# A change to a kernel

A Trainium2 kernel in Tile for eight cores. Each change is traced through the code before it is run; then its result is given, and at the end why.

## The inputs

From the reference program:

~~~python
kernel_name = 'mk_seq_preln_d1_jaxref_r4_8b9ab8'
~~~

The reference program's inputs, by name, type and shape, before any split over the cores:

~~~text
L0_attn_x: bfloat16 [2, 1024, 512]
L0_attn_Wq: bfloat16 [512, 64]
L0_attn_Wk: bfloat16 [512, 64]
L0_attn_Wv: bfloat16 [512, 128]
L0_attn_Wo: bfloat16 [128, 512]
L0_attn_Wb: bfloat16 [512, 64]
L0_attn_bb: bfloat16 [64]
L0_attn_Wd: bfloat16 [512, 64]
L0_attn_bd: bfloat16 [64]
L0_ffn_w1: bfloat16 [1408, 512]
L0_ffn_w2: bfloat16 [1408, 512]
L0_ffn_w3: bfloat16 [512, 1408]
~~~

## The kernel

This version passes the check below.

~~~python
import numpy as np
import ml_dtypes
from concourse import mybir
import concourse.bass as bass
from concourse.libnrt import PhysicalAddress, get_dma_mask_from_physical, logical_to_physical_core_id
A = mybir.AluOpType
F = mybir.ActivationFunctionType
ET = mybir.EngineType
BF = mybir.dt.bfloat16
F32 = mybir.dt.float32
F16 = mybir.dt.float16
I16 = mybir.dt.int16
U16 = mybir.dt.uint16
ALL8 = ("core_a", "core_b", "hbm")
EPS_LN = 1e-5
EPS_Q = 1e-8
NW = 1408 * 512
LEV = [64, 32, 16, 8, 4]
NLEV = len(LEV)
NCOL = 9
def input_shard_spec():
    return {
        "L0_attn_x": ("core_a", ("core_b", "hbm"), None),
        "L0_ffn_w1": (ALL8, None),
        "L0_ffn_w2": (ALL8, None),
        "L0_ffn_w3": (ALL8, None),
    }
def _tables():
    C = 128
    r = np.arange(C)[:, None]
    t = np.arange(C)[None, :]
    M = np.zeros((C, NCOL + 1, C), np.float32)
    M[:, 0] = -1.0 * (r <= t)
    for i, b in enumerate(LEV):
        mid = t // (2 * b) * 2 * b + b
        M[:, 1 + i] = -1.0 * np.where(t < mid, (r > t) & (r < mid), (r >= mid) & (r <= t))
    for j in range(3):
        M[:, 6 + j] = -1.0 * ((r <= t) & (r > 4 * (t // 4) + j))
    M[:, 9] = -1.0 * (r > t)
    mask = np.zeros((C, 3, C), np.float32)
    s = np.arange(C)[:, None]
    mask[:, 0] = (s // 4 == t // 4) & (s <= t)
    for i, b in ((1, 4), (2, 8)):
        mask[:, i] = (s // (2 * b) == t // (2 * b)) & (s % (2 * b) < b) & (t % (2 * b) >= b)
    return M.reshape(C, -1), mask.reshape(C, -1)
def kernel(tc, ins, outs):
    nc = tc.nc
    out = outs[0]
    G8 = [list(range(8))]
    x = ins["L0_attn_x"]
    M_np, mask_np = _tables()
    mt_d = nc.inline_tensor(M_np.astype(np.float16), name="mt")
    mk_d = nc.inline_tensor(mask_np.astype(np.float16), name="mk")
    id_d = nc.inline_tensor(np.eye(128, dtype=np.float32).astype(ml_dtypes.bfloat16), name="ident")
    cm_np = np.zeros((8, 128, 5), np.float32)
    for c in range(8):
        m = [1.0 if j < c % 4 else 0.0 for j in range(3)]
        cm_np[c, :] = [1 - m[1], 1 - m[2], m[0], m[1], m[2]]
    cm_d = nc.inline_tensor(cm_np, name="coremask")
    v, s, pe, gp, sy = nc.vector, nc.scalar, nc.tensor, nc.gpsimd, nc.sync
    with tc.sbuf_pool(name="sb", bufs=1) as sb, tc.psum_pool(name="ps", bufs=1) as ps:
        def T(shape, dt, name):
            return sb.tile(shape, dt, name=name)
        def P(tag, shape=None, dt=F32, name=None):
            return ps.tile(shape or [128, 512], dt, name=name or tag, tag=tag)
        MP = [(0, 4), (4, 8), (8, 11)]
        KP = [(0, 6), (6, 11)]
        gall = T([128, 8, 4], F32, "gall")
        sall = T([128, 8, 130], BF, "sall")
        w12all = [T([128, 8, (b - a) * 128], BF, f"w12all{i}") for i, (a, b) in enumerate(MP)]
        w3all = [T([128, 8, (b - a) * 64], BF, f"w3all{i}") for i, (a, b) in enumerate(KP)]
        land = [T([128, 8, 512], BF, "land0"), T([128, 8, 256], BF, "land1"), T([128, 8, 256], BF, "land2")]
        shared = [gall, sall] + w12all + w3all + land
        with tc.collective(replica_groups=G8, shared_outs=[t[:] for t in shared], sems=13) as cc, \
                tc.manual_schedule(engines={ET.PE, ET.Activation, ET.DVE, ET.SP}):
            sem = iter(cc.sems)
            def bcast(dst, src):
                h = next(sem)
                inc = cc.remote_dma_broadcast_einops(dst[:], src, remote_sem=h, repeat="R p f -> S p R f")
                cc.wait_inc(h, inc, acquire=[dst[:]])
            s.preload_act_table_set("natural_log_exp_and_others")
            x_sb = T([128, 2, 512], BF, "x_sb")
            W3 = T([128, 3, 4, 64], BF, "W3")
            Wv = T([128, 4, 128], BF, "Wv")
            Wq = T([128, 4, 64], BF, "Wq")
            stage = T([128, 4, 64], BF, "stage_wb")
            v4 = lambda nm: ins[nm][:, :].rearrange("(p a) k -> p a k", a=4)
            w12 = [T([88, 2, 512], BF, f"w{i}s") for i in (1, 2)]
            w3s = T([64, 1408], BF, "w3s")
            Mt = T([128, 1280], F16, "Mt")
            mk = T([128, 384], F16, "mk")
            wo = T([128, 512], BF, "wo")
            cm = T([128, 5], F32, "cm")
            ident = T([128, 128], BF, "ident_sb")
            brow = T([1, 128], BF, "brow")
            bst = T([1, 64], BF, "bst")
            sy.dma_start(out=x_sb[:, 0, :], in_=x[0, 0:128, :])
            sy.dma_start(out=stage[:], in_=v4("L0_attn_Wb"))
            sy.dma_start(out=x_sb[:, 1, :], in_=x[0, 128:256, :])
            sy.dma_start(out=W3[:, 1], in_=v4("L0_attn_Wd"))
            sy.dma_start(out=W3[:, 2], in_=v4("L0_attn_Wk"))
            for i, nm in enumerate(("L0_ffn_w1", "L0_ffn_w2")):
                sy.dma_start(out=w12[i][:], in_=ins[nm][:, :].rearrange("(j p) d -> p j d", j=2))
            sy.dma_start(out=Wv[:], in_=v4("L0_attn_Wv"))
            sy.dma_start(out=w3s[:], in_=ins["L0_ffn_w3"][:, :])
            sy.dma_start(out=Mt[:], in_=mt_d[:, :])
            sy.dma_start(out=Wq[:], in_=v4("L0_attn_Wq"))
            sy.dma_start(out=wo[:], in_=ins["L0_attn_Wo"][:, :])
            pid_sp = sy.partition_id()
            sy.dma_start(out=cm[:], in_=cm_d[bass.ds(pid_sp, 1), :, :].rearrange("o p f -> (o p) f"))
            gp.dma_start(out=ident[:], in_=id_d[:, :])
            gp.dma_start(out=bst[:], in_=ins["L0_attn_bb"][:].rearrange("(o k) -> o k", o=1))
            gp.dma_start(out=brow[:, 64:128], in_=ins["L0_attn_bd"][:].rearrange("(o k) -> o k", o=1))
            ones = T([128, 128], BF, "ones")
            gp.memset(ones[:], 1.0)
            onesf = T([128, 128], F32, "onesf")
            gp.memset(onesf[:], 1.0)
            neg = T([128, 128], F16, "neg")
            gp.memset(neg[:], -1.0)
            gp.tensor_scalar(out=brow[:, 0:64], in0=bst[:], scalar1=-1.0, scalar2=None, op0=A.mult)
            gp.dma_start(out=mk[:], in_=mk_d[:, :])
            kz = T([128, 516], BF, "kz")
            gp.memset(kz[:], 0.0)
            tl = T([128, 2], F32, "tl")
            gp.memset(tl[:], 1.0)
            dmy = T([128, 128], BF, "dmy")
            v.memset(dmy[:], 0.0)
            epst = T([128, 1], F32, "epst")
            v.memset(epst[:], EPS_LN)
            gpart = T([128, 4], F32, "gpart")
            v.memset(gpart[:], 0.0)
            s_send = T([128, 130], BF, "s_send")
            v.memset(s_send[:, 128:130], 0.0)
            pid_v = v.partition_id()
            base_v = (pid_v // 4) * 4
            s.activation(W3[:, 0], stage[:], F.Copy, scale=-1.0)
            def fill(dst, n):
                for _ in range(n):
                    pe.matmul(dst[:, 0:128], lhsT=dmy[:], rhs=dmy[:], start=True, stop=True)
            fill(P("b4", name="DM"), 37)
            def stats(src, tag):
                st = T([128, 6], F32, "st" + tag)
                v.bn_stats(st[:], src)
                mv = T([128, 2], F32, "mv" + tag)
                return lambda: (v.bn_aggr(mv[:], st[:]), mv)[1]
            def rstd(mv, tag):
                lv = T([128, 1], F32, "lv" + tag)
                s.activation(lv[:], mv[:, 1:2], F.Ln, bias=epst[:])
                rs = T([128, 1], F32, "rs" + tag)
                s.activation(rs[:], lv[:], F.Exp, scale=-0.5)
                return rs
            xT = T([128, 4, 256], BF, "xT")
            hx = T([128, 2, 512], BF, "hx")
            tpx = [P("b3", [128, 4, 128], BF, "tpx0"), P("b7", [128, 4, 128], BF, "tpx1")]
            TM = [P(f"b{c}", name=f"TM{c}") for c in range(2)]
            KM = P("b4", name="KM")
            V = P("b2", name="V")
            def xpose(c):
                for a in range(4):
                    pe.transpose(tpx[c][:, a, :], hx[:, c, :].rearrange("p (d a) -> p a d", a=4)[:, a, :], ident[:])
            def proj(c):
                cs = slice(c * 128, (c + 1) * 128)
                for a in range(4):
                    pe.matmul(TM[c][:, 0:192], lhsT=xT[:, a, cs], rhs=W3[:, :, a, :], start=(a == 0), stop=False)
                pe.matmul(TM[c][:, 0:128], lhsT=ones[0:1, :], rhs=brow[:, :], start=False, stop=True)
            def projv(c):
                cs = slice(c * 128, (c + 1) * 128)
                for a in range(4):
                    pe.matmul(V[:, c * 128:(c + 1) * 128], lhsT=xT[:, a, cs], rhs=Wv[:, a, :], start=(a == 0), stop=(a == 3))
            def projk(c, g, w, bias):
                cs = slice(c * 128, (c + 1) * 128)
                o = KM[c * 64:(c + 1) * 64, g * 128:(g + 1) * 128]
                for a in range(4):
                    pe.matmul(o, lhsT=w[:, a, :], rhs=xT[:, a, cs], start=(a == 0), stop=(a == 3 and not bias))
                if bias:
                    pe.matmul(o, lhsT=brow[:, 64:128], rhs=ones[0:1, :], start=False, stop=True)
            def apply(dst, src, mv, rs):
                v.tensor_scalar(out=dst, in0=src, scalar1=mv[:, 0:1], scalar2=rs[:], op0=A.subtract, op1=A.mult)
            ab = T([88, 2, 1024], BF, "ab")
            ab3 = T([64, 1408], BF, "ab3")
            def absw(dst, src):
                v.tensor_scalar(out=dst.bitcast(U16), in0=src.bitcast(U16), scalar1=0x7FFF, scalar2=None, op0=A.bitwise_and)
            raw12 = T([128, 1408], BF, "raw12")
            raw3 = T([128, 11, 64], BF, "raw3")
            tpw = {}
            def wpose(i):
                if i < 2:
                    tp = tpw[i] = P(f"b{6 - i}", [128, 4, 176], BF, f"tpw{i}")
                    for k in range(4):
                        for j in range(2):
                            pe.transpose(tp[:, k, j * 88:(j + 1) * 88], w12[i][:, j, k * 128:(k + 1) * 128], ident[0:88, 0:88])
                else:
                    tp = tpw[2] = P("b4", [128, 11, 64], BF, "tpw3")
                    for m in range(11):
                        pe.transpose(tp[:, m, :], w3s[:, m:1408:11], ident[0:64, 0:64])
            def wevac(i, p, f):
                a, b = MP[p]
                o = raw12[:, a * 128:b * 128].rearrange("p (q m w k) -> p w k q m", q=16, w=2, k=4)[:, i]
                f(o, tpw[i][:].rearrange("p k (q m) -> p k q m", m=11)[:, :, :, a:b])
            e = T([128, 2, 128], F32, "e")
            u = T([128, 2, 128], F32, "u")
            l = T([128, 2, 128], F32, "l")
            L = T([128, 2, 64], F16, "L")
            Lf = L[:].rearrange("p c k -> p (c k)")
            dtm = T([128, 2, 64], F32, "dtm")
            dk = T([128, 2, 64], F32, "dk")
            vsb = T([128, 2, 128], BF, "vsb")
            ek = T([128, 128], F32, "ek")
            uk = T([128, 128], F32, "uk")
            lk = T([128, 128], F32, "lk")
            def sp_u(dst, src):
                v.tensor_scalar(out=dst, in0=src, scalar1=1e18, scalar2=1.0, op0=A.min, op1=A.add)
            def sp_L(c):
                v.scalar_tensor_tensor(out=L[:, c], in0=TM[c][:, 0:64], scalar=6.0e4, in1=l[:, c, 0:64], op0=A.min, op1=A.max)
            def sp_d(c):
                v.tensor_tensor(out=dtm[:, c], in0=TM[c][:, 64:128], in1=l[:, c, 64:128], op=A.max)
            f0 = stats(x_sb[:, 0], "a0")
            mv0 = f0()
            f1 = stats(x_sb[:, 1], "a1")
            rs0 = rstd(mv0, "a0")
            mv1 = f1()
            rs1 = rstd(mv1, "a1")
            apply(hx[:, 0], x_sb[:, 0], mv0, rs0)
            xpose(0)
            wpose(0)
            apply(hx[:, 1], x_sb[:, 1], mv1, rs1)
            xpose(1)
            absw(ab[:, 0], w12[0][:].rearrange("p j d -> p (j d)"))
            s.copy(xT[:, :, 0:128], tpx[0][:])
            absw(ab[:, 1], w12[1][:].rearrange("p j d -> p (j d)"))
            v.tensor_copy(xT[:, :, 128:256], tpx[1][:])
            fill(TM[0], 2)
            proj(0)
            proj(1)
            for p in range(3):
                wevac(0, p, s.copy)
            absw(ab3[:], w3s[:])
            s.activation(e[:, 0], TM[0][:, 0:128], F.Exp)
            projv(0)
            projv(1)
            sp_u(u[:, 0], e[:, 0])
            s.activation(l[:, 0], u[:, 0], F.Ln)
            GP = P("b3", name="GP")
            for i in range(2):
                for k in range(8):
                    pe.matmul(GP[:, i:i + 1], lhsT=ab[:, i, k * 128:(k + 1) * 128], rhs=ones[0:88, 0:1], start=(k == 0), stop=(k == 7))
            for k in range(11):
                pe.matmul(GP[:, 2:3], lhsT=ab3[:, k * 128:(k + 1) * 128], rhs=ones[0:64, 0:1], start=(k == 0), stop=(k == 10))
            s.activation(e[:, 1], TM[1][:, 0:128], F.Exp)
            sp_L(0)
            for c in range(2):
                projk(c, 2, W3[:, 1], True)
            sp_u(u[:, 1], e[:, 1])
            s.copy(vsb[:], V[:, 0:256].rearrange("p (c d) -> p c d", c=2))
            s.activation(l[:, 1], u[:, 1], F.Ln)
            sp_d(0)
            v.tensor_copy(gpart[:, 0:3], GP[:, 0:3])
            bcast(gall, gpart[:])
            sp_L(1)
            v.tensor_tensor(out=dk[:, 0], in0=TM[0][:, 128:192], in1=dtm[:, 0], op=A.mult)
            sfx = Mt[:, 1152:1280]
            SU = P("b7", name="SU")
            pe.matmul(SU[:, 0:64], lhsT=sfx, rhs=L[:, 0, :], start=True, stop=False)
            pe.matmul(SU[:, 0:64], lhsT=neg[:], rhs=L[:, 1, :], start=False, stop=True)
            pe.matmul(SU[:, 64:128], lhsT=sfx, rhs=L[:, 1, :], start=True, stop=True)
            pe.matmul(SU[:, 128:192], lhsT=sfx, rhs=L[:, 0, :], start=True, stop=True)
            for h in range(2):
                hs = slice(h * 64, h * 64 + 64)
                pe.matmul(SU[hs, 192:193], lhsT=L[:, 0, :], rhs=neg[:, 0:1], start=True, stop=False)
                pe.matmul(SU[hs, 192:193], lhsT=L[:, 1, :], rhs=neg[:, 0:1], start=False, stop=True)
            pe.matmul(SU[64:128, 193:194], lhsT=L[:, 0, :], rhs=neg[:, 0:1], start=True, stop=True)
            sp_d(1)
            for g, w in ((1, W3[:, 2]), (0, Wq)):
                for c in range(2):
                    projk(c, g, w, False)
            v.tensor_tensor(out=dk[:, 1], in0=TM[1][:, 128:192], in1=dtm[:, 1], op=A.mult)
            es = T([128, 192], F32, "es")
            s.activation(es[:], SU[:, 0:192], F.Exp)
            s.activation(s_send[:, 128:129], SU[:, 192:193], F.Exp)
            s.activation(tl[64:128, 0:1], SU[64:128, 193:194], F.Exp)
            DA = P("b5", name="DA")
            pe.matmul(DA[:], lhsT=Lf, rhs=Mt[:, 512:1024], start=True, stop=True)
            s.activation(ek[:], KM[:, 256:384], F.Exp)
            ks = T([128, 192], BF, "ks")
            v.tensor_tensor(out=ks[:, 0:128], in0=es[:, 0:128], in1=dk[:].rearrange("p c k -> p (c k)"), op=A.mult)
            v.tensor_tensor(out=ks[:, 128:192], in0=es[:, 128:192], in1=dk[:, 0], op=A.mult)
            sp_u(uk[:], ek[:])
            ST = P("b3", name="ST")
            for h in range(2):
                hs = slice(h * 64, h * 64 + 64)
                for c in range(2):
                    pe.matmul(ST[hs, 0:128], lhsT=ks[:, c * 64:(c + 1) * 64], rhs=vsb[:, c, :], start=(c == 0), stop=(c == 1))
            pe.matmul(ST[64:128, 128:256], lhsT=ks[:, 128:192], rhs=vsb[:, 0, :], start=True, stop=True)
            E = T([128, NCOL, 128], BF, "E")
            Ef = E[:].rearrange("p n t -> p (n t)")
            s.activation(Ef[:, 512:1024], DA[:], F.Exp)
            s.activation(lk[:], uk[:], F.Ln)
            v.tensor_copy(s_send[:, 0:128], ST[:, 0:128])
            bcast(sall, s_send[:])
            D2 = P("b2", name="D2")
            pe.matmul(D2[:, 0:128], lhsT=Lf, rhs=Mt[:, 1024:1152], start=True, stop=True)
            wpose(1)
            DB = P("b7", name="DB")
            pe.matmul(DB[:], lhsT=Lf, rhs=Mt[:, 0:512], start=True, stop=True)
            qb = T([128, 128], BF, "qb")
            v.tensor_copy(qb[:], KM[:, 0:128])
            dkm = T([128, 128], F32, "dkm")
            v.tensor_tensor(out=dkm[:], in0=KM[:, 256:384], in1=lk[:], op=A.max)
            s.activation(Ef[:, 1024:1152], D2[:, 0:128], F.Exp)
            dkb = T([128, 128], BF, "dkb")
            s.activation(Ef[:, 0:512], DB[:], F.Exp)
            for p in range(3):
                wevac(1, p, s.copy)
            S0 = T([128, 128], BF, "S0")
            s.copy(S0[64:128], ST[64:128, 128:256])
            v.tensor_tensor(out=dkb[:], in0=KM[:, 128:256], in1=dkm[:], op=A.mult)
            GA = P("b3", name="GA")[:, 0:32]
            pe.matmul(GA, lhsT=onesf[:], rhs=gall[:].rearrange("p r f -> p (r f)"), start=True, stop=True)
            SC, OT, Y = {}, {}, {}
            for c in range(2):
                SC[c] = P(f"b{c}", name=f"SC{c}")
            Q = T([128, NCOL, 128], BF, "Q")
            K = T([128, NLEV, 128], BF, "K")
            def qmul(a, b):
                v.tensor_tensor(out=Q[:, a:b], in0=E[:, a:b], in1=qb[:].unsqueeze(1).to_broadcast([128, b - a, 128]), op=A.mult)
            def kmul(a, b):
                v.tensor_tensor(out=K[:, a:b], in0=E[:, 1 + a:1 + b], in1=dkb[:].unsqueeze(1).to_broadcast([128, b - a, 128]), op=A.mult)
            qmul(4, 9)
            v.tensor_copy(kz[:].rearrange("p (j s) -> p j s", s=129)[:, :, 0:128:4], dkb[:].rearrange("p (t j) -> p j t", j=4))
            kmul(3, 5)
            v.memset(SC[0][:, 384:512], 0.0)
            gam = T([128, 4], F32, "gam")
            v.tensor_reduce(out=gam[:], in_=GA.rearrange("p (r f) -> p f r", r=8), axis=mybir.AxisListType.X, op=A.add)
            inv = T([128, 4], F32, "inv")
            qmul(0, 4)
            v.tensor_scalar(out=inv[:], in0=gam[:], scalar1=1.0 / NW, scalar2=EPS_Q, op0=A.mult, op1=A.add)
            kmul(0, 3)
            v.reciprocal(inv[:], inv[:])
            q12 = T([128, 176, 2, 4], I16, "q12")
            q3 = T([128, 704], I16, "q3")
            s12 = T([128, 1408], BF, "s12")
            s3 = T([128, 704], BF, "s3")
            r12 = raw12[:].rearrange("p (i w k) -> p i w k", w=2, k=4)
            q12f = q12[:].rearrange("p i w k -> p (i w k)")
            def quant(p0, p1):
                a, b = MP[p0][0] * 16, MP[p1 - 1][1] * 16
                for w in range(2):
                    v.tensor_scalar(out=q12[:, a:b, w, :], in0=r12[:, a:b, w, :], scalar1=inv[:, w:w + 1], scalar2=1.0, op0=A.mult, op1=A.min)
                v.tensor_scalar(out=s12[:, 8 * a:8 * b], in0=q12f[:, 8 * a:8 * b], scalar1=-1.0, scalar2=None, op0=A.max)
                for i in range(p0, p1):
                    bcast(w12all[i], s12[:, MP[i][0] * 128:MP[i][1] * 128])
            quant(0, 1)
            wpose(2)
            am = T([128, 2, 512], BF, "am")
            def score_a(c):
                rows = slice(c * 64, (c + 1) * 64)
                S = SC[c]
                for j in range(4):
                    rhs = qb[rows, :] if j == 3 else Q[rows, 6 + j, :]
                    pe.matmul(S[:, 0:128], lhsT=kz[rows, j * 128:(j + 1) * 128], rhs=rhs, start=(j == 0), stop=(j == 3))
                for i, li in ((1, 4), (2, 3)):
                    pe.matmul(S[:, i * 128:(i + 1) * 128], lhsT=K[rows, li, :], rhs=Q[rows, 1 + li, :], start=True, stop=True)
            def score_b(c):
                rows = slice(c * 64, (c + 1) * 64)
                S = SC[c]
                for li in range(3):
                    b = LEV[li]
                    for p0 in range(0, 128, 2 * b):
                        pe.matmul(S[p0:p0 + b, 384 + p0 + b:384 + p0 + 2 * b], lhsT=K[rows, li, p0:p0 + b], rhs=Q[rows, 1 + li, p0 + b:p0 + 2 * b], start=True, stop=True)
            def attend(c, lo, hi):
                o = OT[c][:, 0:128]
                for i in range(lo, hi):
                    pe.matmul(o, lhsT=vsb[:, c, :], rhs=am[:, c, i * 128:(i + 1) * 128], start=(i == 0), stop=False)
            Qw = T([128, 2, 128], BF, "Qw")
            Qc = T([128, 3, 128], BF, "Qc")
            def incoming(c):
                rows = slice(c * 64, (c + 1) * 64)
                o = OT[c][:, 0:128]
                for j in (2, 1, 0):
                    rhs = Qc[rows, 2] if j == 2 else Qw[rows, j]
                    pe.matmul(o, lhsT=Sl[rows, j, :], rhs=rhs, start=False, stop=(j == 0))
            oT = T([128, 256], BF, "oT")
            def wo_mm(c):
                pe.matmul(Y[c][:], lhsT=oT[:, c * 128:(c + 1) * 128], rhs=wo[:], start=False, stop=True)
            cp = T([128, 3], F32, "cp")
            v.tensor_scalar(out=cp[:], in0=cm[:, 2:5], scalar1=tl[:, 0:1], scalar2=None, op0=A.mult)
            fill(SC[0], 8)
            score_a(0)
            score_b(0)
            for j in range(3):
                s.activation(Qc[:, j], Q[:, 0], F.Copy, scale=cp[:, j:j + 1])
            v.memset(SC[1][:, 384:512], 0.0)
            v.tensor_tensor(out=am[:, 0, 0:384], in0=SC[0][:, 0:384], in1=mk[:], op=A.mult)
            s.copy(am[:, 0, 384:512], SC[0][:, 384:512])
            s.copy(raw3[:], tpw[2][:])
            OT[0] = P("b2", name="OT0")
            score_a(1)
            score_b(1)
            Y[0] = P("b5", name="Y0")
            pe.matmul(Y[0][:], lhsT=ident[:], rhs=x_sb[:, 0, :], start=True, stop=False)
            attend(0, 0, 4)
            tt = T([128, 2], F32, "tt")
            v.tensor_tensor(out=tt[:], in0=sall[:, bass.ds(base_v + 1, 2), 128], in1=cm[:, 0:2], op=A.max)
            Sl = T([128, 3, 128], BF, "Sl")
            v.tensor_copy(Sl[:], sall[:, bass.ds(base_v, 3), 0:128])
            v.tensor_scalar(out=Qw[:, 1], in0=Qc[:, 1], scalar1=tt[:, 1:2], scalar2=None, op0=A.mult)
            v.tensor_scalar(out=Qw[:, 0], in0=Qc[:, 0], scalar1=tt[:, 0:1], scalar2=tt[:, 1:2], op0=A.mult, op1=A.mult)
            incoming(0)
            s.copy(oT[:, 0:128], OT[0][:, 0:128])
            wo_mm(0)
            v.tensor_tensor(out=am[:, 1, 0:384], in0=SC[1][:, 0:384], in1=mk[:], op=A.mult)
            s.copy(am[:, 1, 384:512], SC[1][:, 384:512])
            OT[1] = P("b4", name="OT1")
            Y[1] = P("b6", name="Y1")
            pe.matmul(Y[1][:], lhsT=ident[:], rhs=x_sb[:, 1, :], start=True, stop=False)
            attend(1, 0, 4)
            pe.matmul(OT[1][:, 0:128], lhsT=S0[64:128], rhs=Q[64:128, 0, :], start=False, stop=False)
            incoming(1)
            ysb = T([128, 2, 512], F32, "ysb")
            f0 = stats(Y[0][:], "b0")
            mv0 = f0()
            s.copy(ysb[:, 0], Y[0][:])
            rs0 = rstd(mv0, "b0")
            v.tensor_copy(oT[:, 128:256], OT[1][:, 0:128])
            wo_mm(1)
            hy = T([128, 2, 512], BF, "hy")
            x2T = T([128, 2, 4, 128], BF, "x2T")
            tpy = [P("b3", [128, 4, 128], BF, "tpy0"), P("b7", [128, 4, 128], BF, "tpy1")]
            def ypose(c):
                for a in range(4):
                    pe.transpose(tpy[c][:, a, :], hy[:, c, a * 128:(a + 1) * 128], ident[:])
            quant(1, 3)
            for h in range(2):
                hs = slice(h * 256, h * 256 + 256)
                apply(hy[:, 0, hs], ysb[:, 0, hs], mv0, rs0)
            ypose(0)
            f1 = stats(Y[1][:], "b1")
            v.tensor_copy(x2T[:, 0], tpy[0][:])
            mv1 = f1()
            s.copy(ysb[:, 1], Y[1][:])
            rs1 = rstd(mv1, "b1")
            s.preload_act_table_set("sigmoid_and_others")
            apply(hy[:, 1], ysb[:, 1], mv1, rs1)
            v.tensor_scalar(out=q3[:], in0=raw3[:].rearrange("p m h -> p (m h)"), scalar1=inv[:, 2:3], scalar2=1.0, op0=A.mult, op1=A.min)
            v.tensor_scalar(out=s3[:], in0=q3[:], scalar1=-1.0, scalar2=None, op0=A.max)
            for i in range(len(KP)):
                bcast(w3all[i], s3[:, KP[i][0] * 64:KP[i][1] * 64])
            hid = T([128, 2, 11, 128], BF, "hid")
            GR = [(0, 2), (2, 4), (4, 6), (6, 8), (8, 10), (10, 11)]
            XB = [0, 2, 5, 1]
            xn = [0]
            def up(c, g):
                m0, m1 = GR[g]
                n = m1 - m0
                X = P(f"b{XB[xn[0] % 4]}", [128, 2, 2, 128], F32, f"X{c}_{g}")
                xn[0] += 1
                for w in range(2):
                    for m in range(m0, m1):
                        pi = [i for i, (a, b) in enumerate(MP) if a <= m < b][0]
                        st8 = (MP[pi][1] - MP[pi][0]) * 8
                        wv = w12all[pi][:].rearrange("p r f -> p (r f)").rearrange("p (c s) -> p s c", s=st8)
                        for k in range(4):
                            pe.matmul(X[:, w, m - m0, :], lhsT=wv[:, (m - MP[pi][0]) * 8 + w * 4 + k, :], rhs=x2T[:, c, k, :], start=(k == 0), stop=(k == 3))
                sg = sb.tile([128, 2, 128], F32, name="sg", tag="sg", bufs=3)
                s.activation(sg[:, 0:n], X[:, 0, 0:n], F.Sigmoid)
                v.tensor_tensor(out=hid[:, c, m0:m1, :], in0=X[:, 1, 0:n], in1=sg[:, 0:n], op=A.mult)
            def down(c, d0, d1):
                for m in range(11):
                    pi = [i for i, (a, b) in enumerate(KP) if a <= m < b][0]
                    wv = w3all[pi][:].rearrange("p r (m d) -> p m r d", d=64)
                    pe.matmul(Z[c][:, d0 * 64:d1 * 64], lhsT=hid[:, c, m, :], rhs=wv[:, m - KP[pi][0], d0:d1], start=(m == 0), stop=(m == 10))
            def settle(c, d0, d1):
                v.tensor_tensor(out=zsb[:, c, d0:d1], in0=Z[c][:, d0:d1], in1=ysb[:, c, d0:d1], op=A.add)
            zsb = T([128, 2, 512], BF, "zsb")
            Z = {}
            for g in range(2):
                up(0, g)
            ypose(1)
            s.copy(x2T[:, 1], tpy[1][:])
            for g in range(2, 6):
                up(0, g)
            for g in range(2):
                up(1, g)
            Z[0] = P("b3", name="Z0")
            down(0, 0, 8)
            settle(0, 0, 512)
            for g in range(2, 6):
                up(1, g)
            Z[1] = P("b7", name="Z1")
            for h in range(2):
                down(1, 4 * h, 4 * h + 4)
                settle(1, h * 256, h * 256 + 256)
            psem = list(sem)[:6]
            ov = out[:, :, :].rearrange("b t d -> (b t) d").rearrange("(r c p) d -> c p r d", c=2, p=128)
            pieces = [(0, 0, 512), (1, 0, 256), (1, 256, 512)]
            for arm in tc.SwitchCoreId([ET.Pool, ET.SP], n=128):
                r = arm.logical % 8
                phys = [logical_to_physical_core_id(arm.logical - r + q, arm.node_id_4, trn_type="TRN2") for q in range(8)]
                masks = [get_dma_mask_from_physical(p, phys[0]) for p in phys]
                pa = PhysicalAddress.from_phys(phys[0], node_id=arm.node_id_4)
                for i, (c, d0, d1) in enumerate(pieces):
                    if r:
                        cc.remote_dma(land[i][:, r, :], zsb[:, c, d0:d1], remote_sem=psem[2 * i + (r >= 4)], pid=pa.pnc, routing_id=pa.rid, dma_engine_mask=masks[r])
                    else:
                        sy.dma_start(out=ov[c][:, 0, d0:d1], in_=zsb[:, c, d0:d1])
                        for h, (a, b) in enumerate(((1, 4), (4, 8))):
                            cc.wait_inc(psem[2 * i + h], sum(bin(masks[q]).count("1") for q in range(a, b)), acquire=[land[i][:, a:b]])
                            sy.dma_start(out=ov[c][:, a:b, d0:d1], in_=land[i][:, a:b])
~~~

## The check

Each version is built for the chip and then run in the instruction-level simulator with its race detector on. The run must end, and the outputs must be finite and agree with the reference within bounds. A version can fail by a data race, a semaphore race, a deadlock, NaN or inf, wrong values, a read of memory that it has not written, or a refusal by the build. The simulator fills memory that was never written with NaN and refuses most reads of bytes that still belong to an earlier tile. Tile gives a tile its slot at its first write; tiles of one tag take their slots in the order in which the code first writes them, while other ready work may be reordered; a deadlock over slots is found when the kernel is built. The race detector takes semaphore waits and drains, with what follows from them, as order. Queue order serves between TensorE's matmuls and transposes, except in the row-tile case below; on another engine it does not order a compute instruction's write after an earlier compute instruction's read, whatever the distance. It also counts as data races, when nothing orders them, two engines on one PSUM bank and 32-partition quadrant, reads included; two matmuls from different row tiles of one tiling mode into one bank and quadrant; and two Pool instructions in which different Q7 cores both read or both write the same 16 partitions, the cores being counted from each operand's start partition. A wait on an engine's compute instruction covers its earlier compute instructions. Most reads of SBUF or PSUM bytes last written under another tensor's name are refused, padding included.

## Change 1, to the kernel above

~~~diff
--- before.py
+++ after.py
@@ -92,8 +92,10 @@
             wo = T([128, 512], BF, "wo")
             cm = T([128, 5], F32, "cm")
             ident = T([128, 128], BF, "ident_sb")
-            brow = T([1, 128], BF, "brow")
+            brow = T([128, 128], BF, "brow")
             bst = T([1, 64], BF, "bst")
+            bdc = T([128, 1], BF, "bdc")
+            top = T([128, 128], BF, "top")
             sy.dma_start(out=x_sb[:, 0, :], in_=x[0, 0:128, :])
             sy.dma_start(out=stage[:], in_=v4("L0_attn_Wb"))
             sy.dma_start(out=x_sb[:, 1, :], in_=x[0, 128:256, :])
@@ -110,15 +112,22 @@
             sy.dma_start(out=cm[:], in_=cm_d[bass.ds(pid_sp, 1), :, :].rearrange("o p f -> (o p) f"))
             gp.dma_start(out=ident[:], in_=id_d[:, :])
             gp.dma_start(out=bst[:], in_=ins["L0_attn_bb"][:].rearrange("(o k) -> o k", o=1))
-            gp.dma_start(out=brow[:, 64:128], in_=ins["L0_attn_bd"][:].rearrange("(o k) -> o k", o=1))
+            gp.memset(brow[:], 0.0)
+            gp.dma_start(out=brow[0:1, 64:128], in_=ins["L0_attn_bd"][:].rearrange("(o k) -> o k", o=1))
+            gp.memset(top[:], 0.0)
+            gp.memset(top[0:1, :], 1.0)
             ones = T([128, 128], BF, "ones")
             gp.memset(ones[:], 1.0)
             onesf = T([128, 128], F32, "onesf")
             gp.memset(onesf[:], 1.0)
             neg = T([128, 128], F16, "neg")
             gp.memset(neg[:], -1.0)
-            gp.tensor_scalar(out=brow[:, 0:64], in0=bst[:], scalar1=-1.0, scalar2=None, op0=A.mult)
+            gp.tensor_scalar(out=brow[0:1, 0:64], in0=bst[:], scalar1=-1.0, scalar2=None, op0=A.mult)
             gp.dma_start(out=mk[:], in_=mk_d[:, :])
+            for c in range(2):
+                gp.dma_start(out=bdc[c * 64:(c + 1) * 64, :], in_=ins["L0_attn_bd"][:].rearrange("(k o) -> k o", o=1))
+            bdf = T([128, 1], F32, "bdf")
+            gp.tensor_copy(bdf[:], bdc[:])
             kz = T([128, 516], BF, "kz")
             gp.memset(kz[:], 0.0)
             tl = T([128, 2], F32, "tl")
@@ -162,18 +171,16 @@
                 cs = slice(c * 128, (c + 1) * 128)
                 for a in range(4):
                     pe.matmul(TM[c][:, 0:192], lhsT=xT[:, a, cs], rhs=W3[:, :, a, :], start=(a == 0), stop=False)
-                pe.matmul(TM[c][:, 0:128], lhsT=ones[0:1, :], rhs=brow[:, :], start=False, stop=True)
+                pe.matmul(TM[c][:, 0:128], lhsT=top[:], rhs=brow[:], start=False, stop=True)
             def projv(c):
                 cs = slice(c * 128, (c + 1) * 128)
                 for a in range(4):
                     pe.matmul(V[:, c * 128:(c + 1) * 128], lhsT=xT[:, a, cs], rhs=Wv[:, a, :], start=(a == 0), stop=(a == 3))
-            def projk(c, g, w, bias):
+            def projk(c, g, w):
                 cs = slice(c * 128, (c + 1) * 128)
                 o = KM[c * 64:(c + 1) * 64, g * 128:(g + 1) * 128]
                 for a in range(4):
-                    pe.matmul(o, lhsT=w[:, a, :], rhs=xT[:, a, cs], start=(a == 0), stop=(a == 3 and not bias))
-                if bias:
-                    pe.matmul(o, lhsT=brow[:, 64:128], rhs=ones[0:1, :], start=False, stop=True)
+                    pe.matmul(o, lhsT=w[:, a, :], rhs=xT[:, a, cs], start=(a == 0), stop=(a == 3))
             def apply(dst, src, mv, rs):
                 v.tensor_scalar(out=dst, in0=src, scalar1=mv[:, 0:1], scalar2=rs[:], op0=A.subtract, op1=A.mult)
             ab = T([88, 2, 1024], BF, "ab")
@@ -228,97 +235,106 @@
             absw(ab[:, 0], w12[0][:].rearrange("p j d -> p (j d)"))
             s.copy(xT[:, :, 0:128], tpx[0][:])
             absw(ab[:, 1], w12[1][:].rearrange("p j d -> p (j d)"))
+            wpose(1)
             v.tensor_copy(xT[:, :, 128:256], tpx[1][:])
-            fill(TM[0], 2)
             proj(0)
             proj(1)
             for p in range(3):
                 wevac(0, p, s.copy)
             absw(ab3[:], w3s[:])
             s.activation(e[:, 0], TM[0][:, 0:128], F.Exp)
+            wevac(1, 0, s.copy)
             projv(0)
             projv(1)
             sp_u(u[:, 0], e[:, 0])
             s.activation(l[:, 0], u[:, 0], F.Ln)
+            for c in range(2):
+                projk(c, 2, W3[:, 1])
+            s.activation(e[:, 1], TM[1][:, 0:128], F.Exp)
+            sp_L(0)
             GP = P("b3", name="GP")
             for i in range(2):
                 for k in range(8):
                     pe.matmul(GP[:, i:i + 1], lhsT=ab[:, i, k * 128:(k + 1) * 128], rhs=ones[0:88, 0:1], start=(k == 0), stop=(k == 7))
             for k in range(11):
                 pe.matmul(GP[:, 2:3], lhsT=ab3[:, k * 128:(k + 1) * 128], rhs=ones[0:64, 0:1], start=(k == 0), stop=(k == 10))
-            s.activation(e[:, 1], TM[1][:, 0:128], F.Exp)
-            sp_L(0)
-            for c in range(2):
-                projk(c, 2, W3[:, 1], True)
             sp_u(u[:, 1], e[:, 1])
+            s.activation(l[:, 1], u[:, 1], F.Ln)
             s.copy(vsb[:], V[:, 0:256].rearrange("p (c d) -> p c d", c=2))
-            s.activation(l[:, 1], u[:, 1], F.Ln)
             sp_d(0)
+            sp_L(1)
+            s.activation(ek[:], KM[:, 256:384], F.Exp, bias=bdf[:])
+            v.tensor_tensor(out=dk[:, 0], in0=TM[0][:, 128:192], in1=dtm[:, 0], op=A.mult)
+            sp_u(uk[:], ek[:])
             v.tensor_copy(gpart[:, 0:3], GP[:, 0:3])
             bcast(gall, gpart[:])
-            sp_L(1)
-            v.tensor_tensor(out=dk[:, 0], in0=TM[0][:, 128:192], in1=dtm[:, 0], op=A.mult)
+            sp_d(1)
+            s.activation(lk[:], uk[:], F.Ln)
             sfx = Mt[:, 1152:1280]
             SU = P("b7", name="SU")
+            pe.matmul(SU[:, 64:128], lhsT=sfx, rhs=L[:, 1, :], start=True, stop=True)
+            pe.matmul(SU[:, 128:192], lhsT=sfx, rhs=L[:, 0, :], start=True, stop=True)
             pe.matmul(SU[:, 0:64], lhsT=sfx, rhs=L[:, 0, :], start=True, stop=False)
             pe.matmul(SU[:, 0:64], lhsT=neg[:], rhs=L[:, 1, :], start=False, stop=True)
-            pe.matmul(SU[:, 64:128], lhsT=sfx, rhs=L[:, 1, :], start=True, stop=True)
-            pe.matmul(SU[:, 128:192], lhsT=sfx, rhs=L[:, 0, :], start=True, stop=True)
             for h in range(2):
                 hs = slice(h * 64, h * 64 + 64)
                 pe.matmul(SU[hs, 192:193], lhsT=L[:, 0, :], rhs=neg[:, 0:1], start=True, stop=False)
                 pe.matmul(SU[hs, 192:193], lhsT=L[:, 1, :], rhs=neg[:, 0:1], start=False, stop=True)
             pe.matmul(SU[64:128, 193:194], lhsT=L[:, 0, :], rhs=neg[:, 0:1], start=True, stop=True)
-            sp_d(1)
-            for g, w in ((1, W3[:, 2]), (0, Wq)):
-                for c in range(2):
-                    projk(c, g, w, False)
             v.tensor_tensor(out=dk[:, 1], in0=TM[1][:, 128:192], in1=dtm[:, 1], op=A.mult)
+            DA = P("b5", name="DA")
+            pe.matmul(DA[:], lhsT=Lf, rhs=Mt[:, 512:1024], start=True, stop=True)
             es = T([128, 192], F32, "es")
             s.activation(es[:], SU[:, 0:192], F.Exp)
             s.activation(s_send[:, 128:129], SU[:, 192:193], F.Exp)
             s.activation(tl[64:128, 0:1], SU[64:128, 193:194], F.Exp)
-            DA = P("b5", name="DA")
-            pe.matmul(DA[:], lhsT=Lf, rhs=Mt[:, 512:1024], start=True, stop=True)
-            s.activation(ek[:], KM[:, 256:384], F.Exp)
+            for c in range(2):
+                projk(c, 1, W3[:, 2])
             ks = T([128, 192], BF, "ks")
             v.tensor_tensor(out=ks[:, 0:128], in0=es[:, 0:128], in1=dk[:].rearrange("p c k -> p (c k)"), op=A.mult)
             v.tensor_tensor(out=ks[:, 128:192], in0=es[:, 128:192], in1=dk[:, 0], op=A.mult)
-            sp_u(uk[:], ek[:])
+            dkm = T([128, 128], F32, "dkm")
+            dkb = T([128, 128], BF, "dkb")
+            v.scalar_tensor_tensor(out=dkm[:], in0=KM[:, 256:384], scalar=bdf[:], in1=lk[:], op0=A.add, op1=A.max)
+            E = T([128, NCOL, 128], BF, "E")
+            Ef = E[:].rearrange("p n t -> p (n t)")
+            s.activation(Ef[:, 512:1024], DA[:], F.Exp)
             ST = P("b3", name="ST")
             for h in range(2):
                 hs = slice(h * 64, h * 64 + 64)
                 for c in range(2):
                     pe.matmul(ST[hs, 0:128], lhsT=ks[:, c * 64:(c + 1) * 64], rhs=vsb[:, c, :], start=(c == 0), stop=(c == 1))
             pe.matmul(ST[64:128, 128:256], lhsT=ks[:, 128:192], rhs=vsb[:, 0, :], start=True, stop=True)
-            E = T([128, NCOL, 128], BF, "E")
-            Ef = E[:].rearrange("p n t -> p (n t)")
-            s.activation(Ef[:, 512:1024], DA[:], F.Exp)
-            s.activation(lk[:], uk[:], F.Ln)
+            for c in range(2):
+                projk(c, 0, Wq)
+            D2 = P("b2", name="D2")
+            pe.matmul(D2[:, 0:128], lhsT=Lf, rhs=Mt[:, 1024:1152], start=True, stop=True)
+            GA = P("b7", name="GA")[:, 0:32]
+            pe.matmul(GA, lhsT=onesf[:], rhs=gall[:].rearrange("p r f -> p (r f)"), start=True, stop=True)
+            DB = P("b0", name="DB")
+            pe.matmul(DB[:], lhsT=Lf, rhs=Mt[:, 0:512], start=True, stop=True)
+            v.tensor_tensor(out=dkb[:], in0=KM[:, 128:256], in1=dkm[:], op=A.mult)
             v.tensor_copy(s_send[:, 0:128], ST[:, 0:128])
             bcast(sall, s_send[:])
-            D2 = P("b2", name="D2")
-            pe.matmul(D2[:, 0:128], lhsT=Lf, rhs=Mt[:, 1024:1152], start=True, stop=True)
-            wpose(1)
-            DB = P("b7", name="DB")
-            pe.matmul(DB[:], lhsT=Lf, rhs=Mt[:, 0:512], start=True, stop=True)
+            wevac(1, 1, s.copy)
+            wevac(1, 2, s.copy)
+            v.tensor_copy(kz[:].rearrange("p (j s) -> p j s", s=129)[:, :, 0:128:4], dkb[:].rearrange("p (t j) -> p j t", j=4))
             qb = T([128, 128], BF, "qb")
-            v.tensor_copy(qb[:], KM[:, 0:128])
-            dkm = T([128, 128], F32, "dkm")
-            v.tensor_tensor(out=dkm[:], in0=KM[:, 256:384], in1=lk[:], op=A.max)
+            s.copy(qb[:], KM[:, 0:128])
             s.activation(Ef[:, 1024:1152], D2[:, 0:128], F.Exp)
-            dkb = T([128, 128], BF, "dkb")
             s.activation(Ef[:, 0:512], DB[:], F.Exp)
-            for p in range(3):
-                wevac(1, p, s.copy)
             S0 = T([128, 128], BF, "S0")
             s.copy(S0[64:128], ST[64:128, 128:256])
-            v.tensor_tensor(out=dkb[:], in0=KM[:, 128:256], in1=dkm[:], op=A.mult)
-            GA = P("b3", name="GA")[:, 0:32]
-            pe.matmul(GA, lhsT=onesf[:], rhs=gall[:].rearrange("p r f -> p (r f)"), start=True, stop=True)
+            gam = T([128, 4], F32, "gam")
+            inv = T([128, 4], F32, "inv")
+            v.tensor_reduce(out=gam[:], in_=GA.rearrange("p (r f) -> p f r", r=8), axis=mybir.AxisListType.X, op=A.add)
+            cp = T([128, 3], F32, "cp")
+            v.tensor_scalar(out=cp[:], in0=cm[:, 2:5], scalar1=tl[:, 0:1], scalar2=None, op0=A.mult)
+            v.tensor_scalar(out=inv[:], in0=gam[:], scalar1=1.0 / NW, scalar2=EPS_Q, op0=A.mult, op1=A.add)
+            v.reciprocal(inv[:], inv[:])
             SC, OT, Y = {}, {}, {}
             for c in range(2):
-                SC[c] = P(f"b{c}", name=f"SC{c}")
+                SC[c] = P("b1" if c else "b5", name=f"SC{c}")
             Q = T([128, NCOL, 128], BF, "Q")
             K = T([128, NLEV, 128], BF, "K")
             def qmul(a, b):
@@ -326,16 +342,7 @@
             def kmul(a, b):
                 v.tensor_tensor(out=K[:, a:b], in0=E[:, 1 + a:1 + b], in1=dkb[:].unsqueeze(1).to_broadcast([128, b - a, 128]), op=A.mult)
             qmul(4, 9)
-            v.tensor_copy(kz[:].rearrange("p (j s) -> p j s", s=129)[:, :, 0:128:4], dkb[:].rearrange("p (t j) -> p j t", j=4))
             kmul(3, 5)
-            v.memset(SC[0][:, 384:512], 0.0)
-            gam = T([128, 4], F32, "gam")
-            v.tensor_reduce(out=gam[:], in_=GA.rearrange("p (r f) -> p f r", r=8), axis=mybir.AxisListType.X, op=A.add)
-            inv = T([128, 4], F32, "inv")
-            qmul(0, 4)
-            v.tensor_scalar(out=inv[:], in0=gam[:], scalar1=1.0 / NW, scalar2=EPS_Q, op0=A.mult, op1=A.add)
-            kmul(0, 3)
-            v.reciprocal(inv[:], inv[:])
             q12 = T([128, 176, 2, 4], I16, "q12")
             q3 = T([128, 704], I16, "q3")
             s12 = T([128, 1408], BF, "s12")
@@ -349,8 +356,9 @@
                 v.tensor_scalar(out=s12[:, 8 * a:8 * b], in0=q12f[:, 8 * a:8 * b], scalar1=-1.0, scalar2=None, op0=A.max)
                 for i in range(p0, p1):
                     bcast(w12all[i], s12[:, MP[i][0] * 128:MP[i][1] * 128])
+            qmul(0, 4)
+            kmul(0, 3)
             quant(0, 1)
-            wpose(2)
             am = T([128, 2, 512], BF, "am")
             def score_a(c):
                 rows = slice(c * 64, (c + 1) * 64)
@@ -382,34 +390,34 @@
             oT = T([128, 256], BF, "oT")
             def wo_mm(c):
                 pe.matmul(Y[c][:], lhsT=oT[:, c * 128:(c + 1) * 128], rhs=wo[:], start=False, stop=True)
-            cp = T([128, 3], F32, "cp")
-            v.tensor_scalar(out=cp[:], in0=cm[:, 2:5], scalar1=tl[:, 0:1], scalar2=None, op0=A.mult)
-            fill(SC[0], 8)
+            for c in range(2):
+                fill(SC[c][:, 384:512], 1)
             score_a(0)
             score_b(0)
             for j in range(3):
                 s.activation(Qc[:, j], Q[:, 0], F.Copy, scale=cp[:, j:j + 1])
-            v.memset(SC[1][:, 384:512], 0.0)
+            wpose(2)
             v.tensor_tensor(out=am[:, 0, 0:384], in0=SC[0][:, 0:384], in1=mk[:], op=A.mult)
             s.copy(am[:, 0, 384:512], SC[0][:, 384:512])
-            s.copy(raw3[:], tpw[2][:])
             OT[0] = P("b2", name="OT0")
+            attend(0, 0, 4)
             score_a(1)
             score_b(1)
-            Y[0] = P("b5", name="Y0")
-            pe.matmul(Y[0][:], lhsT=ident[:], rhs=x_sb[:, 0, :], start=True, stop=False)
-            attend(0, 0, 4)
             tt = T([128, 2], F32, "tt")
             v.tensor_tensor(out=tt[:], in0=sall[:, bass.ds(base_v + 1, 2), 128], in1=cm[:, 0:2], op=A.max)
             Sl = T([128, 3, 128], BF, "Sl")
             v.tensor_copy(Sl[:], sall[:, bass.ds(base_v, 3), 0:128])
             v.tensor_scalar(out=Qw[:, 1], in0=Qc[:, 1], scalar1=tt[:, 1:2], scalar2=None, op0=A.mult)
             v.tensor_scalar(out=Qw[:, 0], in0=Qc[:, 0], scalar1=tt[:, 0:1], scalar2=tt[:, 1:2], op0=A.mult, op1=A.mult)
+            Y[0] = P("b0", name="Y0")
+            pe.matmul(Y[0][:], lhsT=ident[:], rhs=x_sb[:, 0, :], start=True, stop=False)
             incoming(0)
             s.copy(oT[:, 0:128], OT[0][:, 0:128])
             wo_mm(0)
             v.tensor_tensor(out=am[:, 1, 0:384], in0=SC[1][:, 0:384], in1=mk[:], op=A.mult)
             s.copy(am[:, 1, 384:512], SC[1][:, 384:512])
+            s.copy(raw3[:], tpw[2][:])
+            quant(1, 3)
             OT[1] = P("b4", name="OT1")
             Y[1] = P("b6", name="Y1")
             pe.matmul(Y[1][:], lhsT=ident[:], rhs=x_sb[:, 1, :], start=True, stop=False)
@@ -419,26 +427,26 @@
             ysb = T([128, 2, 512], F32, "ysb")
             f0 = stats(Y[0][:], "b0")
             mv0 = f0()
+            s.copy(oT[:, 128:256], OT[1][:, 0:128])
             s.copy(ysb[:, 0], Y[0][:])
             rs0 = rstd(mv0, "b0")
-            v.tensor_copy(oT[:, 128:256], OT[1][:, 0:128])
             wo_mm(1)
+            f1 = stats(Y[1][:], "b1")
             hy = T([128, 2, 512], BF, "hy")
             x2T = T([128, 2, 4, 128], BF, "x2T")
             tpy = [P("b3", [128, 4, 128], BF, "tpy0"), P("b7", [128, 4, 128], BF, "tpy1")]
             def ypose(c):
                 for a in range(4):
                     pe.transpose(tpy[c][:, a, :], hy[:, c, a * 128:(a + 1) * 128], ident[:])
-            quant(1, 3)
+            fill(P("b5", name="DM2"), 24)
             for h in range(2):
                 hs = slice(h * 256, h * 256 + 256)
                 apply(hy[:, 0, hs], ysb[:, 0, hs], mv0, rs0)
             ypose(0)
-            f1 = stats(Y[1][:], "b1")
-            v.tensor_copy(x2T[:, 0], tpy[0][:])
             mv1 = f1()
             s.copy(ysb[:, 1], Y[1][:])
             rs1 = rstd(mv1, "b1")
+            v.tensor_copy(x2T[:, 0], tpy[0][:])
             s.preload_act_table_set("sigmoid_and_others")
             apply(hy[:, 1], ysb[:, 1], mv1, rs1)
             v.tensor_scalar(out=q3[:], in0=raw3[:].rearrange("p m h -> p (m h)"), scalar1=inv[:, 2:3], scalar2=1.0, op0=A.mult, op1=A.min)
@@ -447,7 +455,7 @@
                 bcast(w3all[i], s3[:, KP[i][0] * 64:KP[i][1] * 64])
             hid = T([128, 2, 11, 128], BF, "hid")
             GR = [(0, 2), (2, 4), (4, 6), (6, 8), (8, 10), (10, 11)]
-            XB = [0, 2, 5, 1]
+            XB = [5, 2, 1, 0]
             xn = [0]
             def up(c, g):
                 m0, m1 = GR[g]
~~~

### Trace

1. The hunks, in order.
   - `brow` grows from [1,128] to [128,128]; new `bdc` [128,1] and `top` [128,128].
   - Pool zeroes `brow` and `top`, sets row 0 of `top` to one, and loads `bd` into `brow[0:1, 64:128]` and, twice, into `bdc`. It then copies `bdc` to fp32 `bdf`.
   - `proj` takes `top` and the whole `brow` as operands; `projk` loses its bias matmul.
   - `wpose(1)` (tag b5) moves up behind `absw(ab[:, 1], ...)`; `fill(TM[0], 2)` goes; `wevac(1, 0, s.copy)` moves up.
   - `projk(c, 2, ...)`, GP, `ek`, `uk`, `lk` and `sp_d(1)` are reordered; `ek` gets `bias=bdf[:]`.
   - `DA` (b5) moves a few lines up; `dkm` becomes a `scalar_tensor_tensor`; `GA` goes to b7, `DB` to b0; `wevac(1, 1)` and `wevac(1, 2)` come after the `sall` broadcast; `qb` goes to ScalarE.
   - `SC[0]` goes from b0 to b5, the memsets of SC become zero matmuls, and `wpose(2)` moves after `score_b(0)`.
   - `Y[0]` goes to b0, `quant(1, 3)` comes earlier, `DM2` is added on b5, and `XB` becomes `[5, 2, 1, 0]`.

2. `brow` and `top`. Who writes the bytes that `proj` reads? `gp.memset(brow[:], 0.0)` covers all 128 rows, then the DMA writes row 0 columns 64..127 and `gp.tensor_scalar` writes row 0 columns 0..63 from `bst`. `top` is zero except row 0. The product `top.T @ brow` is row 0 of `brow` on every output row, the same as the old `ones[0:1, :]` product. The overlapping writes are made under one tile name, so they are tracked accesses, and Pool is not among the manually scheduled engines. Both Pool writes of `top` start at partition 0, so one core keeps the same 16 partitions. Closed.

3. `bdc` and `bdf`. Two DMAs fill partitions 0..63 and 64..127 before `gp.tensor_copy(bdf[:], bdc[:])`. In KM, partition c*64+k carries feature k, so a per-partition bias of `bd[k]` is what the dropped matmul added. Both users of the raw sum receive it: `ek` through `bias=bdf[:]`, `dkm` through `scalar=bdf[:]` with `op0=A.add`. The Trainium skill gives ACTIVATE a [128,1] pointer bias and VectorE a [P,1] scalar, so both operands are legal. In `dkm` only `KM` lies in PSUM, so there is one PSUM tensor input. Closed.

4. Tag b5, which holds one buffer. Its tiles in first-write order are now:
   - `tpw1`, from `wpose(1)`, since `tp = tpw[i] = P(f"b{6 - i}", ...)` gives b5 at i = 1;
   - `DA = P("b5", name="DA")`;
   - `SC[0]`, `DM2`, then some X tiles.
   
   Before the change the order was `DA`, `tpw1`, `Y0`, with the Exp of `DA` ahead of every read of `tpw1`.

5. When does `tpw1` give up b5? Its readers are the three `wevac(1, p, s.copy)`. For p = 0, (a, b) = (0, 4): the line stands after `s.activation(e[:, 0], ...)`, early. For p = 1, columns 4..7 of each 11, and p = 2, columns 8..10, the lines are
   `wevac(1, 1, s.copy)`
   `wevac(1, 2, s.copy)`
   and they stand after `bcast(sall, s_send[:])`. The slot can be handed on only after the p = 2 copy has run.

6. Question: does ScalarE reach those copies without needing `DA`? The context names PE, Activation, DVE and SP in `tc.manual_schedule(engines=...)`, so the ScalarE order is the written order. Between `wevac(1, 0)` and `wevac(1, 1)` that order is: `l[:,0]`, `e[:,1]`, `l[:,1]`, `vsb`, `ek`, `lk`, `es`, the `s_send` Exp, the `tl` Exp, then
   `s.activation(Ef[:, 512:1024], DA[:], F.Exp)`
   and only then the two copies. So ScalarE stops at the Exp until `DA` has been computed.

7. The other side. On TensorE the line is `pe.matmul(DA[:], lhsT=Lf, rhs=Mt[:, 512:1024], ...)`, the first write of `DA`, and so the moment it takes its b5 slot. With bufs=1 and `tpw1` still having two unread thirds, it waits for `wevac(1, 2)`.
   - `DA` matmul waits for `wevac(1, 2)` on ScalarE.
   - `wevac(1, 2)` stands behind the Exp of `DA` on ScalarE.
   - The Exp waits for the `DA` matmul.
   
   Can the copies be moved ahead of the Exp? ScalarE is a manually ordered engine, and ScalarE queues are strict FIFO per the Trainium skill. Can `DA` sit elsewhere? Its tag is b5, the tag of `tpw1`, with a single buffer. The cycle has three edges and none depends on timing or data.

8. The remaining places, briefly.
   - b7: `SU` is last read by the `tl` Exp, before `GA` is written; `GA` is read by the `gam` reduce before `tpy1`. No cycle.
   - b0: `TM0` is last read by `dk[:, 0]` on DVE, before `DB`; `DB` is read by the `Ef[:, 0:512]` Exp before `Y0` is written. Fine.
   - b3: `GP` is read by the `gpart` copy on DVE, which stands before the `ks` products that feed `ST`. Fine.
   - b4: `KM` is read last by `dkb` and `qb`, then `tpw3`, whose `raw3` copy precedes `OT1`. Fine.
   - Zero fills: `fill(SC[c][:, 384:512], 1)` writes 128 columns of zeros, covering the parts `score_b` leaves untouched. `dmy` was zeroed at the start.

9. Is there an earlier failure? The broadcasts keep their order gall, sall, w12all 0, 1, 2, w3all, so semaphores are drawn as before. No new operand breaks an engine rule in the steps above. The slot cycle of step 7 is met while the slots are being allocated, when the build finds TensorE and ScalarE each waiting on the other, before anything is simulated. It holds on every schedule the manual order permits. Forecast: a deadlock over the b5 slot, between `DA` and `tpw1`.

Verdict before the run: it deadlocks (chance of passing: 3 in 100).

### Result

The version deadlocked.

~~~text
concourse.bass_interp.DeadlockException: Deadlock detected!
Tile DA_377 (needed by I-378, InstMatmult from kernel.py::286) is waiting for a slot of tag 'b5' of pool 'ps' (bufs=1); all of that tag's slots are held by tpw1_279.
If the tiles on a line above must be live at the same time, raise bufs= for their tag or give some of them another tag.
Core 0, ins I-383, InstMatmult from kernel.py::183 deadlocked waiting for instruction I-378, InstMatmult from kernel.py::286 to start in instruction I-383
Core 0, ins I-384, InstMatmult from kernel.py::183 deadlocked waiting for instruction I-383, InstMatmult from kernel.py::183 to start in instruction I-384
Core 0, ins I-385, InstMatmult from kernel.py::183 deadlocked waiting for instruction I-384, InstMatmult from kernel.py::183 to start in instruction I-385
Core 0, ins I-390, InstMatmult from kernel.py::183 deadlocked waiting for instruction I-386, InstMatmult from kernels/tile_own_6
~~~

## Trying a fix

Step 7 found this cycle: `DA_377`, needed by matmul I-378, waits for the one `b5` slot (bufs=1) held by `tpw1_279`. The printed text is cut off. Both late `wevac` copies must precede `DA`'s Exp; after `lk` they also precede `DA` in the code.

~~~diff
--- before.py
+++ after.py
@@ -271,4 +271,6 @@
             sp_d(1)
             s.activation(lk[:], uk[:], F.Ln)
+            wevac(1, 1, s.copy)
+            wevac(1, 2, s.copy)
             sfx = Mt[:, 1152:1280]
             SU = P("b7", name="SU")
@@ -317,6 +319,4 @@
             v.tensor_copy(s_send[:, 0:128], ST[:, 0:128])
             bcast(sall, s_send[:])
-            wevac(1, 1, s.copy)
-            wevac(1, 2, s.copy)
             v.tensor_copy(kz[:].rearrange("p (j s) -> p j s", s=129)[:, :, 0:128:4], dkb[:].rearrange("p (t j) -> p j t", j=4))
             qb = T([128, 128], BF, "qb")
~~~

The two copies need only `tpw1`, which TensorE writes before `proj(0)`, so ScalarE can finish them without `DA`; the slot then passes to `DA` and its Exp can follow. No tile or semaphore is added, and the columns written in `raw12` stay the same. The remaining risk is a fault hidden by the deadlock, such as the zero matmuls into `SC` or the later slot hand-offs, though their order reads as acyclic. Chance of passing: 84 in 100.

The patched version passed the check.

The run confirms that the patched version passes the simulator's check; it was not run on a chip. The patch cures the fault. It gives up the late place of the two copies behind the `sall` broadcast: on ScalarE they now run ahead of `es`. "must precede `DA`'s Exp" holds only while both tiles share `b5`; a tag whose own tiles leave room for one of the two would be another cure, and a place right after the `tl` Exp would also break the cycle.

## Why change 1 failed

The deciding rule is that a tag with one buffer gives its slot at a tile's first write and hands it on only after that tile's last use, which for `tpw1` is its last read. The text under "The check" gives the first write, and the message the single slot. Before the change `wpose(1)` stood behind `DA` and its Exp in the code, so `DA` came first in b5 and waited for no read of `tpw1`.

On a chip. The build stops while the instructions are being ordered, so no program exists and nothing reaches a chip.

The trace in hindsight. The forecast was right, and steps 4 to 7 decided it and hold. The failing run settles that the build stops on this slot. The patched version passed with every operand and tag of the change kept, which bears out steps 2, 3 and 8 in the simulator. Only the place of two copies differs.

To carry over. When a first write is moved earlier in a manually ordered kernel with one buffer per tag, list the tag's next tile and check that every read of the moved tile comes, on its engine, before any instruction that needs that next tile, directly or through another engine.
